# A change to a kernel

A Trainium2 kernel in raw Bass. Each change is traced through the code before it is run; then its result is given, and at the end why.

## The inputs

The reference program's inputs, by name, type and shape:

~~~text
x: float32 [4, 512, 256]
ctx_1024: float32 [4, 1024, 256]
L0_attn_Wq: float32 [256, 256]
L0_attn_bq: float32 [256]
L0_attn_Wk: float32 [256, 256]
L0_attn_bk: float32 [256]
L0_attn_Wv: float32 [256, 2048]
L0_attn_bv: float32 [2048]
L0_attn_gamma: float32 [256]
L0_attn_beta: float32 [256]
L0_xattn_Wq: float32 [256, 1024]
L0_xattn_Wk: float32 [256, 1024]
L0_xattn_Wv: float32 [256, 1024]
L0_xattn_Wo: float32 [1024, 256]
L0_ffn_router_w: float32 [8, 256]
L0_ffn_w1_w: float32 [8, 1024, 256]
L0_ffn_w1_b: float32 [8, 1024]
L0_ffn_w2_w: float32 [8, 256, 1024]
L0_ffn_w2_b: float32 [8, 256]
L0_ffn_wg_w: float32 [8, 1024, 256]
L0_ffn_wg_b: float32 [8, 1024]
L1_attn_W_qkv: float32 [256, 768]
L1_attn_qn_w: float32 [256]
L1_attn_kn_w: float32 [256]
L1_attn_W_out: float32 [256, 256]
L1_attn_b_out: float32 [256]
L1_xattn_Wv: float32 [16, 16]
L1_xattn_Wk: float32 [16, 16]
L1_xattn_Wq: float32 [16, 16]
L1_xattn_Wo: float32 [256, 256]
L1_xattn_bo: float32 [256]
L1_ffn_gate_w: float32 [16, 256]
L1_ffn_w_gate: float32 [16, 256, 128]
L1_ffn_w_up: float32 [16, 256, 128]
L1_ffn_w_down: float32 [16, 128, 256]
L1_ffn_sw_gate: float32 [256, 128]
L1_ffn_sw_up: float32 [256, 128]
L1_ffn_sw_down: float32 [128, 256]
~~~

## The kernel

This version passes the check below. Parts that the changes do not touch are left out, as marked.

~~~python
from contextlib import ExitStack
import numpy as np
import concourse.bass as bass
from concourse import mybir
F32 = mybir.dt.float32
F32R = mybir.dt.float32r
BF16 = mybir.dt.bfloat16
I32 = mybir.dt.int32
ALU = mybir.AluOpType
ACT = mybir.ActivationFunctionType
AX = mybir.AxisListType
P = 128
NT = 16
NB = 4
D = 256
S = 512
# ... lines 17 to 20 left out
NBLK = (2 * NT * P + 8 * (BLK - 1)) // BLK
NE = 16
# ... lines 23 to 25 left out
    def wait_ge(self, sem, n):
        if n > self.met.get(sem.name, 0):
            self.met[sem.name] = n
            self.e.wait_ge(sem, n)
class Turns:
    def __init__(self, banks):
        self.banks, self.order, self.at = banks, [], {}
    def add(self, *use):
        self.at[use] = len(self.order)
# ... lines 35 to 40 left out
def program(nc, a, out):
    with ExitStack() as ctx:
        def sem(name):
            return ctx.enter_context(nc.semaphore(name))
# ... lines 45 to 47 left out
        def stage_sems(c, k, tag, names, skip=0):
            first = kept + k % 2 * set_n + skip
            assert skip + len(names.split()) <= set_n
            return {n: c.enter_context(nc.semaphore(f"{tag}_{n}", first + i)) for i, n in enumerate(names.split())}
# ... lines 52 to 59 left out
        def sbuf(c, name, shape, dt=F32):
            return c.enter_context(nc.sbuf_tensor(name, shape, dt))
# ... lines 62 to 64 left out
        yr = [nc.dram_tensor(f"yr{i}", (4, S), F32, kind="Internal").ap() for i in range(2)]
# ... lines 66 to 155 left out
        def l0_attention(c, w_x, cT_x, ax):
# ... lines 157 to 164 left out
            xh = sbuf(c, "a_xh", [P, NT // 2, D])
            wv = sbuf(c, "a_wv", [P, 2, 8 * D])
# ... lines 167 to 173 left out
            E = [[sbuf(c, f"a_E0{j}", [P, S]) for j in range(2)], [ax["E0"], ax["E1"]]]
            C = [sbuf(c, "a_C0", [P, 16]), ax["C"]]
            R = [sbuf(c, "a_R0", [P, S]), ax["R"]]
            OT = [sbuf(c, "a_OT0", [P, 2, S]), ax["OT"]]
# ... lines 178 to 182 left out
            ob = one_bank[4]
            at = {
# ... lines 185 to 190 left out
            once = {(0, 0): [("v", 0, 0), ("tp0", 1, 0), ("tp0", 1, 1)], (0, 1): [("v", 1, 0)], (0, 3): [("prefetch", 0, 0)],
# ... lines 192 to 198 left out
            def side(u, t):
                if u < 0:
                    return first
                o = list(once.get((u, t), ()))
                for name, du, i in at[t]:
                    v = u + du
                    second = name in ("ot", "st", "nr", "tp") and v % 2 == 0
                    later = v == n - 1 and name in ("rec", "mul", "ot", "st", "nr", "tp")
                    if name == "pv" and 0 < u * T + t <= n * T:
                        o.append((name, u, t))
                    elif name != "pv" and 0 <= v < n and not (second or later):
                        o.append((name, v, i))
                return o
# ... lines 212 to 238 left out
            def scores(pe, u, t):
# ... lines 240 to 254 left out
            def values(pe, gt):
                v, kt = gt // T, gt % T
# ... lines 257 to 429 left out
                            pool.e.tensor_tensor(OT[v // 2 % 2][:, v % 2, :], E[v % 2][0][:], R[v % 2][:], ALU.mult).then_inc(s["mul"], 1)
# ... lines 431 to 469 left out
        def l0_cross(c, cT0, w0, ax, rt):
            n, T, NBK, scale = 32, 4, 3, 0.125
            s = stage_sems(c, 1, "x", "proj hi lo vm vc max red mq turn nm score exp pv add ev den dc rec mul ob res one pad aden adc arec adr arb amul aob ares rt mulq wh wl ch cl xh xl")
            wo = sbuf(c, "x_wo", [P, 8, D])
# ... lines 474 to 483 left out
            E = [ax["E1"], ax["E0"]]
            R = [sbuf(c, "x_R0", [P, S]), ax["R"]]
            OT = [sbuf(c, "x_OT0", [P, 2, S]), ax["OT"]]
# ... lines 487 to 497 left out
            ob = one_bank[4]
# ... lines 499 to 501 left out
            at = {
# ... lines 503 to 516 left out
            def side(u, t):
                o = list(before.get((u, t), ()))
                for name, du, i in at[t]:
                    v = u + du
                    first = name in ("ind", "mb", "kb", "cs", "qs") and v % 8
                    pair = name in ("wo", "res") and v % 2 == 0
                    last = name in ("st", "nr", "tp", "rt") and v % 8 != 7
                    ends = name == "pv" and not 0 <= u * T + t - 1 < n * T
                    if name == "pv" and not ends:
                        o.append((name, u, t))
                    elif name != "pv" and 0 <= v < n and not (first or pair or last):
                        o.append((name, v, i))
                return o
# ... lines 530 to 571 left out
            def scores(pe, u, t):
# ... lines 573 to 578 left out
                for i in range(2):
                    gt, kt = 2 * (u * T + t) + i, 2 * t + i
# ... lines 581 to 589 left out
            def values(pe, gs):
                v = gs // T
                for i in range(2):
                    gt, kt = 2 * gs + i, 2 * (gs % T) + i
# ... lines 594 to 600 left out
            def pe_prog(pe):
                begin(pe)
                for u, t in windows():
                    scores(pe, u, t)
                    for name, v, j in side(u, t):
# ... lines 606 to 631 left out
                        elif name == "v":
# ... lines 633 to 635 left out
                            for q in range(4):
                                kt = 4 * j + q
# ... lines 638 to 695 left out
            def act_prog(act):
# ... lines 697 to 699 left out
                for u, t in windows():
                    for i in range(2):
                        gt, kt = 2 * (u * T + t) + i, 2 * t + i
# ... lines 703 to 813 left out
                            dve.e.tensor_tensor(xv, ring.bank("wo", v, j).rearrange("p (t d) -> p t d", t=2), xv, ALU.add).then_inc(s["res"], 1)
# ... lines 815 to 839 left out
            def pool_prog(pool):
# ... lines 841 to 846 left out
                for u, t in windows():
                    for i in range(2):
                        gt, kt = 2 * (u * T + t) + i, 2 * t + i
# ... lines 850 to 855 left out
                    for name, v, j in side(u, t):
                        if name in ("ws", "cs", "qs") and v > 0:
                            low(pool, name, v, j)
                        elif name == "mul" and v < last_u:
                            pool.wait_ge(s["ev"], v + 1)
                            pool.wait_ge(s["rec"], 4 * (v + 1))
                            pool.wait_ge(s["ob"], 2 * (v // 2 - 1))
                            pool.e.tensor_tensor(OT[v // 2 % 2][:, v % 2, :], E[v % 2][:], R[v % 2][:], ALU.mult).then_inc(s["mul"], 1)
                        elif name == "st":
                            pool_rstd(pool, 8 + v // 8)
                        elif name == "amul":
                            pool.wait_ge(s["arb"], 16 * 4)
                            pool.e.tensor_tensor(ax["OT"][:, 1, :], ax["E0"][:], ax["R"][:], ALU.mult).then_inc(s["amul"], 1)
                        elif name == "ast":
                            pool_rstd(pool, 7)
            def sp_prog(sp):
# ... lines 872 to 875 left out
                sp.e.dma_start(ax["C"][:], yd[1].rearrange("h (a n) -> (h a) n", n=16)).then_inc(s["adc"], 16)
                for u, t in windows():
                    for name, v, j in side(u, t):
                        if name == "arec":
                            sp.wait_ge(s["arec"], 1)
                            sp.e.dma_start(yr[1].rearrange("h (a n) -> (h a) n", n=16), ax["C"][:]).then_inc(s["adr"], 16)
                            sp.wait_ge(s["adr"], 16)
                            for h in range(4):
                                sp.e.dma_start(ax["R"][32 * h:32 * h + 32, :], yr[1][h].partition_broadcast(32)).then_inc(s["arb"], 16)
                        elif name == "tp" and j == 1:
                            b = v // 8
                            sp.wait_ge(ln["nrm"], 4 * (9 + b))
                            sp.e.dma_start(xd.rearrange("(t p) d -> p t d", p=P)[:, 4 * b:4 * b + 4, :], x[:, 4 * b:4 * b + 4, :]).then_inc(mx["sc"], 16)
# ... lines 889 to 897 left out
            return pe_prog, act_prog, dve_prog, pool_prog, sp_prog
        def l1_cross(c, wy, nx):
            wo, bo, wqk, wv, part = wy["wo"], wy["bo"], wy["wqk"], wy["wv"], wy["part"]
# ... lines 901 to 907 stand in the diff
            V = [sbuf(c, f"y_V{i}", [P, 8, 8, 32]) for i in range(2)]
# ... lines 909 to 916 stand in the diff
            NMt = sbuf(c, "y_NM", [36, S], F32R)
            NM = [NMt[0:4, :], NMt[32:36, :]]
            ones = sbuf(c, "y_ones", [4, SX])
            M = sbuf(c, "y_M", [P, S])
            ring = Turns(one_bank[5:8])
            ob = one_bank[4]
# ... lines 923 to 957 stand in the diff
                        ring.add(name, v, i)
                    elif name == "tp":
                        ring.add("tp", 20 + v // 4, i)
            def take(pe, *use):
                prev = ring.before(*use)
                if prev is not None:
# ... lines 964 to 966 left out
                    elif name == "turn":
# ... lines 968 to 972 left out
                    elif name == "wo":
                        pe.wait_ge(s["res"], 4 * (v // 4) + i + 1)
                    elif name == "tp":
                        pe.wait_ge(ln["xt"], 4 * v + 2 * i + 2)
                    elif name == "gwt":
                        pe.wait_ge(s["gT"], 1)
# ... lines 979 to 984 stand in the diff
            def values(pe, gv):
                v, kt = gv // T, gv % T
                if kt == 0:
                    pe.wait_ge(s["ev"], v)
                    pe.wait_ge(s["vc"], 2 * (v // 2) + 2)
                    pe.wait_ge(s["one"], 2)
                for h in range(4):
                    pe.wait_ge(s["exp"], 2 * gv + h // 2 + 1)
                    m = pe.e.matmul(ob[32 * h:32 * h + 32, :], V[v // 2 % 2][:, kt, v % 2 * 4 + h, :],
                                    Pt[(2 * gv + h // 2) % 4][:, h % 2, :], start=kt == 0, stop=kt == T - 1)
                m.then_inc(s["pv"], 1)
            def scores(pe, gt, half):
# ... lines 997 to 1007 left out
            def pe_prog(pe):
                begin(pe)
                for u, t in windows():
                    gt = u * T + t
                    for name, v, j in side(u, t):
# ... lines 1013 to 1024 left out
                        elif name == "turn":
                            bank = take(pe, "turn", v, j)
                            pe.wait_ge(s["mq"], v + 1)
                            for qt in range(4):
                                m = pe.e.transpose(bank[0:4, qt * P:(qt + 1) * P], Mq[v % 2][:, qt, :], ident[:])
                            m.then_inc(s["turn"], 1)
                        elif name == "k":
# ... lines 1032 to 1034 left out
                            pe.e.matmul(bank, wqk[:, 1, v % 2, :], cT[hf][:, j * 512:(j + 1) * 512],
                                        start=True, stop=True).then_inc(s["proj"], 1)
                        elif name == "q":
                            bank = take(pe, "q", v, j)
                            pe.e.matmul(bank, wqk[:, 0, v % 2, :], xT[:, hf, b * S:(b + 1) * S], start=True, stop=True).then_inc(s["proj"], 1)
                        elif name == "v":
# ... lines 1041 to 1043 left out
                            for q in range(4):
                                kt = 4 * j + q
                                m = pe.e.matmul(bank[:, q * P:(q + 1) * P], cT[hf][:, kt * P:(kt + 1) * P], wv[:],
                                                start=True, stop=True)
# ... lines 1048 to 1057 stand in the diff
                        elif name == "gwt":
                            bank = take(pe, "gwt", v, j)
                            pe.wait_ge(s["gs"], 3)
                            for k in range(2):
                                m = pe.e.transpose(bank[:, k * NE:(k + 1) * NE], gw[:, k * P:(k + 1) * P], ident[0:NE, 0:NE])
                            m.then_inc(s["gtp"], 1)
                        elif name == "gate":
                            bank = take(pe, "gate", v, j)
                            pe.wait_ge(s["gT"], 1)
                            pe.wait_ge(ln["xt"], 4 * 23)
                            pe_gate(pe, s, 0, 12, bank)
            def act_prog(act):
                begin(act)
                for u, t in windows():
                    for name, v, j in side(u, t):
                        if name == "sc":
                            act.wait_ge(s["pv"], v - 1)
# ... lines 1075 to 1077 left out
                        elif name in ("k", "q"):
                            p = 3 * v + (j if name == "k" else 2)
                            r = slice(j * 512, j * 512 + 512)
# ... lines 1081 to 1086 left out
                        elif name == "v":
                            act.wait_ge(s["vm"], 2 * (v // 2) + j + 1)
                            act.wait_ge(s["pv"], 2 * T * (v // 2 - 1))
                            act.e.activation(V[v // 2 % 2][:, 4 * j:4 * j + 4, :, 0:16],
                                             ring.bank("v", v, j).rearrange("p (t h c) -> p t h c", t=4, h=8),
                                             ACT.Copy).then_inc(s["vc"], 1)
                        elif name == "turn":
                            act.wait_ge(s["turn"], v + 1)
                            act.wait_ge(s[f"row{v % 2}"], 16 * 5 * (v // 2))
# ... lines 1096 to 1102 stand in the diff
                            act_turn(act, 20 + v // 4, v // 4, j, ring.bank("tp", 20 + v // 4, j))
                        elif name == "gw":
                            act.wait_ge(nw["gw"], 16)
                            act.e.activation(nx["gsq"][0:NE, :], gw[:], ACT.Square, accum_out=gn[:, 0:1]).then_inc(s["gsq"], 1)
                            act.wait_ge(s["gsq"], 1)
# ... lines 1108 to 1110 left out
                        elif name == "gwt":
                            act.wait_ge(s["gtp"], 1)
                            act.e.activation(nx["gwT"][:], ring.bank("gwt", v, j)[:, 0:2 * NE].rearrange("p (k n) -> p k n", k=2),
                                             ACT.Copy).then_inc(s["gT"], 1)
                        elif name == "comb":
                            act_sigmoid(act, s, 0, 12)
            def dve_prog(dve):
                begin(dve)
                for u, t in windows():
                    for name, v, j in side(u, t):
# ... lines 1121 to 1126 left out
                        elif name == "mq":
                            dve.wait_ge(s["red"], 32 * (v + 1))
                            dve.wait_ge(s["turn"], v - 1)
                            dve.e.tensor_reduce(Mq[v % 2][:].rearrange("p q h -> p h q"), Mx[v % 2][:], AX.X,
                                                ALU.max).then_inc(s["mq"], 1)
                        elif name == "rec":
                            dve.wait_ge(s[f"dc{v % 2}"], 16 * (v // 2 + 1))
                            dve.e.reciprocal(C[v % 2][:], C[v % 2][:]).then_inc(s["rec"], 1)
                        elif name == "res":
                            xv = x[:, 4 * b + j, :]
                            dve.wait_ge(s["xb"], b + 1)
                            dve.wait_ge(s["ob"], 4 * b + j + 1)
                            dve.e.tensor_tensor(xv, ring.bank("wo", v, j)[:, 0:D], xv, ALU.add).then_inc(s["res"], 1)
                        elif name == "st":
                            dve.wait_ge(s["res"], 4 * b + j + 1)
# ... lines 1142 to 1144 left out
                        elif name == "gw":
                            dve.wait_ge(s["gpow"], 1)
                            dve.e.tensor_scalar(gn[:, 2:3], gn[:, 1:2], 1e-12, None, ALU.max).then_inc(s["gs"], 1)
                            dve.wait_ge(s["gs"], 1)
                            dve.e.reciprocal(gn[:, 3:4], gn[:, 2:3]).then_inc(s["gs"], 1)
                            dve.wait_ge(s["gs"], 2)
                            dve.e.tensor_scalar(gw[:], gw[:], gn[:, 3:4], None, ALU.mult).then_inc(s["gs"], 1)
                        elif name == "comb":
                            dve_gate(dve, s, 0, 12, ring.bank("gate", v, 0))
            def pool_prog(pool):
# ... lines 1155 to 1158 left out
                for u, t in windows():
                    for name, v, j in side(u, t):
                        if name == "xb":
                            b = v // 4
                            pool.wait_ge(yw["bo"], 16)
                            xv = x[:, 4 * b:4 * b + 4, :]
                            pool.e.tensor_tensor(xv, xv, bo[:].unsqueeze(1).broadcast_to([P, 4, D]), ALU.add).then_inc(s["xb"], 1)
                        elif name in ("k", "q"):
                            p = 3 * v + (j if name == "k" else 2)
                            r = slice(j * 512, j * 512 + 512)
# ... lines 1169 to 1171 left out
                            if name == "k":
                                pool.wait_ge(s["lo"], p)
                                pool.e.tensor_scalar(M[:], K[v % NBK][0][:, r].bitcast(F32), part[:, 0:1], None, ALU.mult).then_inc(s["part"], 1)
                                pool.wait_ge(s["part"], 2 * v + j + 1)
                                pool.e.tensor_tensor(K[v % NBK][1][:, r], F[p % 3][:], M[:], ALU.subtract).then_inc(s["lo"], 1)
                            else:
                                pool.e.tensor_tensor(Q[v % NBK][1][:], F[p % 3][:], Q[v % NBK][0][:].bitcast(F32),
# ... lines 1179 to 1187 stand in the diff
                            pool.wait_ge(g["half"], 1)
                            pool.wait_ge(s["gsq"], 1)
                            pool.e.tensor_tensor(gn[:, 1:2], gn[:, 0:1], ex[0:NE, 1, 0:1], ALU.pow).then_inc(s["gpow"], 1)
                        elif name == "comb":
                            pool_gate(pool, s, 0, 12)
            def sp_prog(sp):
                begin(sp, True)
                sp.e.dma_start(gw[:], a["n_gw"]).then_inc(nw["gw"], 16)
                for e_ in range(3):
                    sp.e.dma_start(nx["WG"][e_][:], a["n_w1"][e_]).then_inc(nw[f"wg{e_}"], 16)
                    sp.e.dma_start(nx["WD"][e_][:], a["n_w2"][e_]).then_inc(nw[f"wd{e_}"], 16)
                for u, t in windows():
                    for name, v, j in side(u, t):
                        if name == "turn":
# ... lines 1202 to 1206 left out
                                sp.e.dma_start(Q[v % NBK][1][32 * h + 16:32 * h + 17, :].bitcast(F32),
                                               NM[v % 2][h:h + 1, :].bitcast(F32)).then_inc(s[f"row{v % 2}"], 16)
                        elif name == "ev" and v < n - 1:
# ... lines 1210 to 1215 stand in the diff
                        elif name == "rec":
                            sp.wait_ge(s["rec"], v + 1)
# ... lines 1218 to 1226 stand in the diff
                            sp.wait_ge(s["proj"], 3 * v + 2)
                            sp.e.dma_start(cT[hf][:], a["ctxT"][v // 4 + 1][:, hf, :]).then_inc(yw[f"c{hf}"], 16)
            return pe_prog, act_prog, dve_prog, pool_prog, sp_prog
        def pe_gate(pe, s, t0, t1, bank):
            for t in range(t0, t1):
                for k in range(2):
                    m = pe.e.matmul(bank[:, (t - t0) * NE:(t - t0 + 1) * NE], xT[:, k, t * P:(t + 1) * P], nx["gwT"][:, k, :],
                                    start=k == 0, stop=k == 1)
            m.then_inc(s["rt"], 1)
        def act_squares(act, s, t0, first, last):
            for t in range(first, last):
                act.wait_ge(s["xsq"], t - t0)
                act.e.activation(nx["gsq"][:], x[:, t, :], ACT.Square, accum_out=nx["xss"][:, t:t + 1]).then_inc(s["xsq"], 1)
        def act_sigmoid(act, s, t0, t1):
            act.wait_ge(s["lg"], 1)
            act.e.activation(nx["sc"][:, t0:t1, :], nx["sc"][:, t0:t1, :], ACT.Exp, scale=-1.0).then_inc(s["sig"], 1)
        def pool_gate(pool, s, t0, t1):
            pool.wait_ge(g["half"], 1)
            pool.wait_ge(s["xsq"], t1 - t0)
            pool.e.tensor_tensor(nx["xr"][:, t0:t1], nx["xss"][:, t0:t1], ex[:, 1, t0:t1], ALU.pow).then_inc(s["xpow"], 1)
        def dve_gate(dve, s, t0, t1, bank):
            v, nr, n = dve.e, [0], t1 - t0
            xr, sc, sc2, v8, ssum, comb = (nx[w][:, t0:t1] for w in ("xr", "sc", "sc2", "v8", "ssum", "comb"))
            def then(r):
                r.then_inc(s["chain"], 1)
                nr[0] += 1
                dve.wait_ge(s["chain"], nr[0])
            dve.wait_ge(s["xpow"], 1)
            then(v.tensor_scalar(xr, xr, 1e-12, None, ALU.max))
            then(v.reciprocal(xr, xr))
            dve.wait_ge(s["rt"], 1)
            v.tensor_tensor(sc, bank[:, 0:n * NE].rearrange("p (t e) -> p t e", e=NE), wide(xr, NE), ALU.mult).then_inc(s["lg"], 1)
            dve.wait_ge(s["sig"], 1)
# ... lines 1260 to 1278 left out
        def l0_experts(c, wl, wy, rt, posi, gab):
# ... lines 1280 to 1295 left out
            gT = sbuf(c, "m_gT", [8, NT, P])
# ... lines 1297 to 1317 left out
            thr, earlier, turn = cst[:, 0:16], cst[:, 16:80].rearrange("p (e f) -> p e f", e=8), cst[:, 80:80 + NBLK]
# ... lines 1319 to 1438 left out
            def dve_prog(dve):
                enter(dve, 2)
                v, nr = dve.e, [0]
# ... lines 1442 to 1445 left out
                lg = rt["lg"]
                dve.wait_ge(mx["lg"], 4)
                then(v.tensor_reduce(red[:, 0, :], lg[:], AX.X, ALU.max))
                v.tensor_tensor(p8, lg[:], wide(red[:, 0, :], 8), ALU.subtract).then_inc(m["lg"], 1)
# ... lines 1450 to 1463 left out
                v.tensor_tensor(gates[:], M[:], p8, ALU.mult).then_inc(m["gate"], 1)
# ... lines 1465 to 1592 left out
        def l1_linear(c, wl, posi, gab):
            wqkv, wout, qkw, bo, bd = (wl[n] for n in ("w", "wo", "qkw", "bo", "bd"))
# ... lines 1595 to 1601 left out
            rec = sbuf(c, "l_rec", [P, 2, 2, 8])
# ... lines 1603 to 1793 left out
                            dve.e.tensor_scalar(v, v, rs[:, t, si:si + 1], 0.0, ALU.mult, ALU.max).then_inc(l["sc"], 1)
# ... lines 1795 to 1818 left out
                        dve.e.tensor_tensor(x[:, t, :], x[:, t, :], bo[:], ALU.add).then_inc(l["xb"], 1)
# ... lines 1820 to 1824 left out
            def pool_prog(pool):
                def gather(t):
                    if t >= 8:
                        pool.wait_ge(l["com"], 2 * (t - 8) + 2)
                    for i in range(2):
                        pool.e.indirect_dma_start(GA[t % 8][:, i, :], None, ys,
                                                  bass.IndirectOffsetOnAxis(ap=posi[:, t, i:i + 1], axis=0)).then_inc(mx[f"ga{t % 8}"], 16)
# ... lines 1832 to 1838 left out
                for w in work:
# ... lines 1840 to 1846 left out
                    elif w[0] == "qkv":
                        t = w[1]
                        pool.wait_ge(l["sq"], 2 * t + 2)
                        pool.e.tensor_scalar(rs[:, t, :], ss[:, t, :], 1.0 / D, 1e-6, ALU.mult, ALU.add).then_inc(l["eps"], 1)
# ... lines 1851 to 1860 left out
        def l1_experts(c, wy, nx):
            WG, WD, xss, comb, gwT = nx["WG"], nx["WD"], nx["xss"], nx["comb"], nx["gwT"]
            E, C, R, OT, wo = nx["E"], nx["C"], nx["R"], nx["OT"], wy["wo"]
            H = [sbuf(c, f"n_h{i}", [P, 512]) for i in range(3)]
# ... lines 1865 to 1871 stand in the diff
            steps += [(e_, nb) for e_ in range(2, NE + 1) for nb in range(NB)]
            def done(e_):
                return max(n for n, w in enumerate(steps) if w[0] == e_) + 1 if e_ >= 0 else 0
            def begin(e, clears=False):
                enter(e, 5, clears)
            def pe_prog(pe):
                begin(pe)
                def down(n):
# ... lines 1880 to 1882 left out
                    for i in range(2):
                        q = 2 * n + i
                        pe.wait_ge(s["acc"], 2 * (q - 1))
# ... lines 1886 to 1888 left out
                        r.then_inc(s["down"], 1)
                for n, (e_, nb) in enumerate(steps):
                    bank = T2[n % 2]
                    tok = slice(nb * S, (nb + 1) * S)
                    pe.wait_ge(s["h"], n - 1)
                    pe.wait_ge(s["wl"], e_ + 1)
                    pe.wait_ge(s["xl"], nb + 1)
# ... lines 1896 to 1900 left out
                    r.then_inc(s["up"], 1)
                    if n > 0:
                        down(n - 1)
                    if n == 1:
                        pe.wait_ge(s["mul"], 1)
# ... lines 1906 to 1914 stand in the diff
                            pe.wait_ge(s["res"], h + 1)
                            pe_turn(pe, 23, 3, h, A[h])
                    elif n == 4:
                        pe.wait_ge(ln["xt"], 4 * 24)
                        pe_gate(pe, s, 12, NT, A[0])
                down(len(steps) - 1)
            def act_prog(act):
                begin(act)
                def split_expert(e_):
                    act.wait_ge(nw[f"wg{e_ % 3}"], 16 * (e_ // 3 + 1))
                    act.wait_ge(s["up"], done(e_ - 2))
                    act.e.activation(WP[e_ % 2][0][:], WG[e_ % 3][:], ACT.Copy).then_inc(s["wh"], 1)
                def split_batch(nb):
                    tok = slice(nb * S, (nb + 1) * S)
                    act.e.activation(xp[0][:, :, tok], xT[:, :, tok], ACT.Copy).then_inc(s["xh"], 1)
# ... lines 1930 to 1934 left out
                for n, (e_, nb) in enumerate(steps):
                    act.wait_ge(s["up"], n + 1)
# ... lines 1937 to 1948 left out
            def dve_prog(dve):
# ... lines 1950 to 1954 left out
                    v.tensor_tensor(xp[1][:, :, tok], xT[:, :, tok], xp[0][:, :, tok].bitcast(F32), ALU.subtract).then_inc(s["xl"], 1)
                def down(n):
# ... lines 1957 to 1967 left out
                                v.tensor_tensor(x[:, t, :], src, x[:, t, :], ALU.add).then_inc(s["acc"], 1)
                    if e_ == NE:
                        dve.wait_ge(s["acc"], 4 * n + 4)
# ... lines 1971 to 1974 left out
                dve.wait_ge(s["dc"], 16)
                v.reciprocal(C[:], C[:]).then_inc(s["rec"], 1)
                for n, (e_, nb) in enumerate(steps):
                    dve.wait_ge(s["g"], n + 1)
                    dve.wait_ge(s["down"], 2 * (n - 2))
                    v.tensor_tensor(H[n % 3][:], T2[n % 2][:, 1, :], G[n % 2][:], ALU.mult).then_inc(s["h"], 1)
                    if n == 6:
                        dve.wait_ge(s["xsq"], 4)
                    if n > 0:
                        down(n - 1)
                    if n == 1:
                        for i in range(2):
                            xv = x[:, 12 + 2 * i:14 + 2 * i, :]
                            dve.wait_ge(s["ob"], i + 1)
                            v.tensor_tensor(xv, A[i].rearrange("p (t d) -> p t d", t=2), xv, ALU.add).then_inc(s["res"], 1)
                        dve.wait_ge(s["res"], 2)
# ... lines 1991 to 1997 left out
                    if steps[n] == (NE, nb) and nb > 0:
                        dve_norm(dve, 24 + nb - 1, nb - 1)
                down(len(steps) - 1)
                dve_norm(dve, 27, 3)
            def pool_prog(pool):
                begin(pool)
                def split_expert(e_):
                    pool.wait_ge(s["wh"], e_ + 1)
                    pool.wait_ge(s["up"], done(e_ - 2))
                    pool.e.tensor_tensor(WP[e_ % 2][1][:], WG[e_ % 3][:], WP[e_ % 2][0][:].bitcast(F32),
                                         ALU.subtract).then_inc(s["wl"], 1)
# ... lines 2009 to 2015 stand in the diff
                    split_expert(e_)
                for b in range(NB):
                    pool_rstd(pool, 24 + b)
# ... lines 2019 to 2031 stand in the diff
                    sp.wait_ge(s["down"], 2 * done(e_ - 3))
                    sp.e.dma_start(WD[e_ % 3][:], a["n_w2"][e_]).then_inc(nw[f"wd{e_ % 3}"], 16)
                outv = out.rearrange("b (i p) d -> p (b i) d", p=P)
# ... lines 2035 to 2039 left out
        xw = sems("xp", "w0 w1 c0 c1 wo rw ones ind cm mb kb")
        yw = sems("yp", "w c0 c1 bo xb")
        lw = sems("lp", "w b")
        mx = sems("mp", "sc lg xb0 xb1 xb2 ga0 ga1 ga2 ga3 ga4 ga5 ga6 ga7")
        nw = sems("np", "gw wg0 wg1 wg2 wd0 wd1 wd2")
        nx = {}
        rt = {"rw": sbuf(ctx, "m_rw", [P, 2, 8]), "lg": sbuf(ctx, "m_lg", [P, NT, 8])}
        stages = []
        with ExitStack() as c1:
            cT_x = sbuf(c1, "x_cT0", [P, 2, SX])
            w_x = sbuf(c1, "x_w", [P, 2, 3, P])
            ax = {n: sbuf(c1, f"ax_{n}", sh) for n, sh in (("E0", [P, S]), ("E1", [P, S]), ("C", [P, 16]), ("R", [P, S]), ("OT", [P, 2, S]))}
            with ExitStack() as c0:
                stages.append(l0_attention(c0, w_x, cT_x, ax))
# ... lines 2054 to 2060 stand in the diff
                                                             ("bo", [P, D]), ("bd", [P, P + 8]))}
                m = stage_sems(c2, 2, "m", "cst lg pe inv im idx chain M gate scan pm own pos posi gtp gT b2m b2x xtp xt up g u gelu h htp ht down y "
                                           "fb0 fb1 w0 w1 w2 v0 v1 ys0 ys1")
                posi = sbuf(c2, "m_posi", [P, NT, 2], I32)
                gab = sbuf(c2, "m_gab", [P, 2, NT])
                with ExitStack() as c0:
# ... lines 2067 to 2073 stand in the diff
            nx["WG"] = [sbuf(c1, f"n_wg{i}", [P, 2, 2, P]) for i in range(3)]
            nx["WD"] = [sbuf(c1, f"n_wd{i}", [P, D]) for i in range(3)]
            with ExitStack() as c0:
                stages.append(l1_cross(c0, wy, nx))
            with ExitStack() as c0:
                stages.append(l1_experts(c0, wy, nx))
        block = ctx.enter_context(nc.Block())
        @block.tensor
        def _(eng):
            pe = Seat(eng)
            for st in stages:
                st[0](pe)
        @block.scalar
        def _(eng):
            act = Seat(eng)
            for st in stages:
# ... lines 2090 to 2105 left out
def layouts(i):
    f = lambda n: np.asarray(i[n])
    kt = lambda w: np.ascontiguousarray(w.reshape(-1, P, w.shape[-1]).transpose(1, 0, 2))
    o = {"x": f("x").reshape(2048, D), "ident": np.eye(P, dtype=np.float32)}
    two = lambda v: v.reshape(2, P).T
# ... lines 2111 to 2119 left out
    up = lambda w: w.transpose(0, 2, 1).reshape(8, 2, P, 1024).transpose(0, 2, 1, 3)
# ... lines 2121 to 2123 left out
    o["m_cst"] = np.concatenate([np.arange(16) * BLK, np.tril(np.ones((8, 8)), -1).ravel(), np.arange(NBLK), np.arange(P)]).astype(np.float32)
    tile = np.repeat(np.arange(NT), 2)
    o["m_ptc"] = np.stack([np.stack([tile, np.full(2 * NT, p)], 1) for p in range(P)]).astype(np.float32)
    o["m_tri"] = np.stack([np.triu(np.ones((P, P), np.float32), 1), np.ones((P, P), np.float32)], 1)
    o["m_b2"] = f("L0_ffn_w2_b")
    o["l_w"], o["l_wo"] = kt(f("L1_attn_W_qkv")), kt(f("L1_attn_W_out"))
    o["l_qkw"] = np.concatenate([f("L1_attn_qn_w"), f("L1_attn_kn_w")])
    o["l_bo"] = f("L1_attn_b_out")
    eye8 = np.kron(np.eye(8, dtype=np.float32), np.ones((16, 1), np.float32))
    o["l_bd"] = np.concatenate([np.repeat(eye8, 16, 1), eye8], 1)
    blk = np.zeros((8, 16, 2, 8, 32), np.float32)
    wv = np.zeros((8, 16, 8, 16), np.float32)
    for h in range(8):
        for z, name in enumerate(("L1_xattn_Wq", "L1_xattn_Wk")):
            blk[h, :, z, h, 0:16] = blk[h, :, z, h, 16:32] = f(name).T
        wv[h, :, h, :] = f("L1_xattn_Wv").T
# ... lines 2140 to 2148 stand in the diff
    o["n_w1"] = np.stack([ex("L1_ffn_w_gate", "L1_ffn_sw_gate"), ex("L1_ffn_w_up", "L1_ffn_sw_up")], 3)
    o["n_w2"] = np.concatenate([f("L1_ffn_sw_down")[None], f("L1_ffn_w_down")], 0)
    return {k: np.ascontiguousarray(v) for k, v in o.items()}
def kernel(**inputs):
# ... lines 2153 to 2156 left out
    for name, v in layouts(inputs).items():
# ... lines 2158 to 2163 left out
~~~

## The check

Each version is built for the chip and then run in the instruction-level simulator with its race detector on. The run must end, and the outputs must be finite and agree with the reference within bounds. A version can fail by a data race, a semaphore race, a deadlock, NaN or inf, wrong values, a read of memory that it has not written, or a refusal by the build. The simulator fills memory that was never written with NaN and refuses most reads of bytes that still belong to an earlier tile.

## Change 1, to the kernel above

~~~diff
--- before.py
+++ after.py
@@ -901,7 +901,7 @@
             cT = [wy["c0"], wy["c1"]]
             n, T, NBK, scale = 16, 8, 3, 1.0 / 16
             s = stage_sems(c, 4, "y", "proj hi cf lo vm vc one ones part max red mq turn nm score exp pv ev rec mul ob res xb "
-                                      "row0 row1 den0 den1 dc0 dc1 dr0 dr1 rb0 rb1 gsq gpow gs gtp gT xsq xpow rt lg sig chain")
+                                      "row0 row1 oc0 oc1 den0 den1 dc0 dc1 dr0 dr1 rb0 rb1 gsq gpow gs gtp gT xsq xpow rt lg sig chain")
             K = [[sbuf(c, f"y_K{i}{j}", [P, SX], F32R) for j in range(2)] for i in range(NBK)]
             Q = [[sbuf(c, f"y_Q{i}{j}", [P, S], F32R) for j in range(2)] for i in range(NBK)]
             F = [sbuf(c, f"y_F{i}", [P, S]) for i in range(3)]
@@ -909,8 +909,8 @@
             Pt = [sbuf(c, f"y_P{i}", [P, 2, S]) for i in range(4)]
             E = [sbuf(c, "y_E0", [P, S]), nx["E"]]
             C = [sbuf(c, "y_C0", [P, 16]), nx["C"]]
-            R = [sbuf(c, "y_R0", [P, S]), nx["R"]]
-            OT = [sbuf(c, "y_OT0", [P, 4, S]), nx["OT"]]
+            R = nx["R"]
+            OT = [sbuf(c, "y_OT0", [P, 2, S]), nx["OT"]]
             gw, gn = nx["gw"], nx["gn"]
             Mx = [sbuf(c, f"y_Mx{i}", [P, 4, 4, 2]) for i in range(2)]
             Mq = [sbuf(c, f"y_Mq{i}", [P, 4, 4]) for i in range(2)]
@@ -923,35 +923,34 @@
             def maxima(t):
                 j = 4 * ((t + 3) % T)
                 return [("max", 2 if t > 4 else 1, j + i) for i in range(4)]
-            beside = {0: [("k", 2, 0)], 1: [("k", 2, 1)], 2: [("q", 2, 0)], 3: [("v", 2, 0), ("wo", -2, 0)], 4: [("v", 2, 1), ("wo", -2, 1)],
-                      5: [("wo", -2, 2)], 6: [("wo", -2, 3)], 7: []}
-            behind = {0: [("ev", -1, 0), ("xb", 0, 0)], 1: [("nr", -3, 0)], 2: [("nr", -3, 1)], 3: [("rec", -1, 0), ("res", -2, 0), ("nr", -3, 2)],
-                      4: [("res", -2, 1), ("st", -2, 0), ("nr", -3, 3), ("tp", -3, 0)],
-                      5: [("turn", 1, 0), ("mul", -1, 0), ("res", -2, 2), ("st", -2, 1)],
-                      6: [("res", -2, 3), ("st", -2, 2), ("tp", -3, 1)], 7: [("st", -2, 3)]}
-            at = {t: [*([("mq", 1, 0)] if t == 5 else []), ("sc", 0, 0), *maxima(t)[:2], ("sc", 0, 1), *maxima(t)[2:3], *beside[t],
-                      ("pv", 0, t), *maxima(t)[3:], *behind[t]] for t in range(T)}
+            beside = {0: [("k", 2, 0)], 1: [("k", 2, 1)], 2: [("q", 2, 0)], 3: [("v", 2, 0), ("wo", -2, 0), ("res", -2, 0)],
+                      4: [("v", 2, 1), ("wo", -2, 1), ("res", -2, 1)], 5: [("turn", 1, 0), ("wo", -2, 2), ("res", -2, 2)],
+                      6: [("wo", -2, 3), ("res", -2, 3)], 7: []}
+            behind = {0: [("ev", -1, 0), ("xb", 0, 0)], 1: [("nr", -3, 0)], 2: [("nr", -3, 1)], 3: [("rec", -1, 0), ("nr", -3, 2)],
+                      4: [("st", -2, 0), ("nr", -3, 3), ("tp", -3, 0)], 5: [("mul", -1, 0), ("st", -2, 1)],
+                      6: [("st", -2, 2), ("tp", -3, 1)], 7: [("st", -2, 3)]}
             def windows():
                 return [(u, t) for u in range(-3, n) for t in range(T)] + [(n, 0)]
             gate = {0: [("gw", n - 1, 0)], 1: [("squares", n - 1, 0), ("gwt", n - 1, 0)], 2: [("squares", n - 1, 1), ("gate", n - 1, 0)],
                     3: [("squares", n - 1, 2)], 4: [("squares", n - 1, 3)], 5: [("comb", n - 1, 0)]}
-            def side(u, t):
+            def live(u, t, items):
                 o = []
-                for name, du, i in at[t]:
+                for name, du, i in items:
                     v = u + du
-                    if name == "pv" and 0 <= u * T + t - 1 < n * T:
-                        o.append((name, u, t))
-                        continue
-                    if name == "sc" and 0 <= u < n and t < T:
-                        o.append((name, u * T + t, i))
-                        continue
-                    once = name == "v" and v % 2 or name in ("pv", "sc")
+                    once = name == "v" and v % 2
                     last = name in ("wo", "res", "st", "nr", "tp") and v % 4 != 3
                     first = name == "xb" and v % 4
                     later = v == n - 1 and name in ("rec", "mul", "wo", "res", "st", "nr", "tp")
                     if 0 <= v < n and not (once or last or first or later):
                         o.append((name, v, i))
-                return o + (gate.get(t, []) if u == n - 1 else [])
+                return o
+            def side(u, t):
+                scores = [("sc", u * T + t, i) for i in range(2) if 0 <= u < n and t < T]
+                mx, mid = live(u, t, maxima(t)), live(u, t, beside[t])
+                pv = [("pv", u, t)] if 0 <= u * T + t - 1 < n * T else []
+                k = 2 if mid else 3
+                return [*live(u, t, [("mq", 1, 0)] if t == 5 else []), *scores[:1], *mx[:2], *scores[1:], *mx[2:k], *mid, *pv, *mx[k:],
+                        *live(u, t, behind[t]), *(gate.get(t, []) if u == n - 1 else [])]
             for u, t in windows():
                 for name, v, i in side(u, t):
                     if name in ("max", "turn", "k", "q", "v", "wo", "gwt", "gate"):
@@ -979,6 +978,8 @@
                 return ring.bank(*use)
             def max_of(j):
                 return j // 8, j // 4 % 2, (2, 3, 0, 1)[j % 4]
+            def rows(v, h):
+                return slice(64 * (v % 2) + 16 * h, 64 * (v % 2) + 16 * h + 16)
             def begin(e, clears=False):
                 enter(e, 4, clears)
                 e.wait_ge(ln["xt"], 4 * 20)
@@ -1048,10 +1049,10 @@
                             m.then_inc(s["vm"], 1)
                         elif name == "wo":
                             bank = take(pe, "wo", v, j)
-                            pe.wait_ge(s["mul"], v + 1)
-                            for kk in range(4):
+                            pe.wait_ge(s["mul"], 2 * (b + 1))
+                            for kk in range(2):
                                 m = pe.e.matmul(bank[:, 0:D], OT[b % 2][:, kk, j * P:(j + 1) * P], wo[:, kk, :],
-                                                start=kk == 0, stop=kk == 3)
+                                                start=kk == 0, stop=kk == 1)
                             m.then_inc(s["ob"], 1)
                         elif name == "tp":
                             pe_turn(pe, 20 + b, b, j, take(pe, "tp", 20 + b, j))
@@ -1096,7 +1097,7 @@
                             act.e.activation(NM[v % 2], ring.bank("turn", v, 0)[0:4, :], ACT.Copy, scale=-1.0).then_inc(s["nm"], 1)
                         elif name == "ev":
                             act.wait_ge(s["pv"], T * (v + 1))
-                            act.wait_ge(s["mul"], v - 1)
+                            act.wait_ge(s[f"oc{v % 2}"], 16 * 4 * (v // 2))
                             act.wait_ge(s[f"den{v % 2}"], 16 * (v // 2))
                             act.e.activation(E[v % 2][:], ob, ACT.Copy).then_inc(s["ev"], 1)
                         elif name == "tp":
@@ -1179,9 +1180,10 @@
                                                      ALU.subtract).then_inc(s["lo"], 1)
                         elif name == "mul":
                             pool.wait_ge(s[f"rb{v % 2}"], 16 * 4 * (v // 2 + 1))
-                            pool.wait_ge(s["ev"], v + 1)
-                            pool.wait_ge(s["ob"], 4 * (v // 4 - 1))
-                            pool.e.tensor_tensor(OT[v // 4 % 2][:, v % 4, :], E[v % 2][:], R[v % 2][:], ALU.mult).then_inc(s["mul"], 1)
+                            pool.wait_ge(s[f"oc{v % 2}"], 16 * 4 * (v // 2 + 1))
+                            if v % 2:
+                                o = OT[v // 4 % 2][:, v // 2 % 2, :]
+                                pool.e.tensor_tensor(o, o, R[:], ALU.mult).then_inc(s["mul"], 1)
                         elif name == "st" and j == 3:
                             pool_rstd(pool, 20 + v // 4)
                         elif name == "gw":
@@ -1210,6 +1212,10 @@
                             sp.wait_ge(s["ev"], v + 1)
                             sp.wait_ge(s[f"dc{v % 2}"], 16 * (v // 2))
                             sp.e.dma_start(yd[v % 2], E[v % 2][16:P:32, :]).then_inc(s[f"den{v % 2}"], 16)
+                            sp.wait_ge(s["ob"], 4 * (v // 4 - 1))
+                            for h in range(4):
+                                sp.e.dma_start(OT[v // 4 % 2][rows(v, h), v // 2 % 2, :],
+                                               E[v % 2][32 * h:32 * h + 16, :]).then_inc(s[f"oc{v % 2}"], 16)
                             sp.wait_ge(s[f"den{v % 2}"], 16 * (v // 2 + 1))
                             sp.wait_ge(s[f"dr{v % 2}"], 16 * (v // 2))
                             sp.e.dma_start(C[v % 2][:], yd[v % 2].rearrange("h (a n) -> (h a) n", n=16)).then_inc(s[f"dc{v % 2}"], 16)
@@ -1218,9 +1224,9 @@
                             sp.wait_ge(s[f"rb{v % 2}"], 16 * 4 * (v // 2))
                             sp.e.dma_start(yr[v % 2].rearrange("h (a n) -> (h a) n", n=16), C[v % 2][:]).then_inc(s[f"dr{v % 2}"], 16)
                             sp.wait_ge(s[f"dr{v % 2}"], 16 * (v // 2 + 1))
-                            sp.wait_ge(s["mul"], v - 1)
+                            sp.wait_ge(s["mul"], v // 2)
                             for h in range(4):
-                                sp.e.dma_start(R[v % 2][32 * h:32 * h + 32, :], yr[v % 2][h].partition_broadcast(32)).then_inc(s[f"rb{v % 2}"], 16)
+                                sp.e.dma_start(R[rows(v, h), :], yr[v % 2][h].partition_broadcast(16)).then_inc(s[f"rb{v % 2}"], 16)
                         elif name == "k" and j == 1 and v % 4 in (1, 3) and v // 4 + 1 < NB:
                             hf = v // 2 % 2
                             sp.wait_ge(s["vm"], 2 * (v // 2) + 2)
@@ -1865,7 +1871,7 @@
             G = [sbuf(c, f"n_g{i}", [P, 512]) for i in range(2)]
             xp = [sbuf(c, f"n_xp{i}", [P, 2, NT * P], F32R) for i in range(2)]
             WP = [[sbuf(c, f"n_wp{i}{j}", [P, 2, 2, P], F32R) for j in range(2)] for i in range(2)]
-            s = stage_sems(c, 5, "n", "xsq xpow rt lg sig chain den dc rec dr rb mul ob res wh wl xh xl up g h down acc o")
+            s = stage_sems(c, 5, "n", "xsq xpow rt lg sig chain den oc dc rec dr rb mul ob res wh wl xh xl up g h down acc o")
             A, V2 = one_bank[0:2], one_bank[6:8]
             T2 = [PS[:, 2:4, :], PS[:, 4:6, :]]
             steps = [(e_, nb) for e_ in range(2) for nb in range(3)] + [(e_, 3) for e_ in range(2)]
@@ -1906,9 +1912,9 @@
                         for i in range(2):
                             for j in range(2):
                                 qt = 2 * i + j
-                                for kk in range(4):
+                                for kk in range(2):
                                     r = pe.e.matmul(A[i][:, j * D:(j + 1) * D], OT[:, kk, qt * P:(qt + 1) * P], wo[:, kk, :],
-                                                    start=kk == 0, stop=kk == 3)
+                                                    start=kk == 0, stop=kk == 1)
                             r.then_inc(s["ob"], 1)
                     elif n == 3:
                         for h in range(2):
@@ -2009,7 +2015,8 @@
                 split_expert(0)
                 split_expert(1)
                 pool.wait_ge(s["rb"], 16 * 4)
-                pool.e.tensor_tensor(OT[:, 3, :], E[:], R[:], ALU.mult).then_inc(s["mul"], 1)
+                pool.wait_ge(s["oc"], 16 * 4)
+                pool.e.tensor_tensor(OT[:, 1, :], OT[:, 1, :], R[:], ALU.mult).then_inc(s["mul"], 1)
                 pool_rstd(pool, 23)
                 pool_gate(pool, s, 12, NT)
                 for e_ in range(2, NE + 1):
@@ -2019,13 +2026,15 @@
             def sp_prog(sp):
                 begin(sp, True)
                 sp.e.dma_start(yd[1], E[16:P:32, :]).then_inc(s["den"], 16)
+                for h in range(4):
+                    sp.e.dma_start(OT[64 + 16 * h:80 + 16 * h, 1, :], E[32 * h:32 * h + 16, :]).then_inc(s["oc"], 16)
                 sp.wait_ge(s["den"], 16)
                 sp.e.dma_start(C[:], yd[1].rearrange("h (a n) -> (h a) n", n=16)).then_inc(s["dc"], 16)
                 sp.wait_ge(s["rec"], 1)
                 sp.e.dma_start(yr[1].rearrange("h (a n) -> (h a) n", n=16), C[:]).then_inc(s["dr"], 16)
                 sp.wait_ge(s["dr"], 16)
                 for h in range(4):
-                    sp.e.dma_start(R[32 * h:32 * h + 32, :], yr[1][h].partition_broadcast(32)).then_inc(s["rb"], 16)
+                    sp.e.dma_start(R[64 + 16 * h:80 + 16 * h, :], yr[1][h].partition_broadcast(16)).then_inc(s["rb"], 16)
                 for e_ in range(3, NE + 1):
                     sp.wait_ge(s["wl"], e_ - 2)
                     sp.e.dma_start(WG[e_ % 3][:], a["n_w1"][e_]).then_inc(nw[f"wg{e_ % 3}"], 16)
@@ -2054,7 +2063,7 @@
             with ExitStack() as c0:
                 stages.append(l0_cross(c0, cT_x, w_x, ax, rt))
         with ExitStack() as c1:
-            wy = {n: sbuf(c1, f"y_{n}", sh) for n, sh in (("wo", [P, 4, D]), ("bo", [P, D]), ("wqk", [P, 2, 2, P]), ("wv", [P, P]), ("part", [P, 1]),
+            wy = {n: sbuf(c1, f"y_{n}", sh) for n, sh in (("wo", [P, 2, D]), ("bo", [P, D]), ("wqk", [P, 2, 2, P]), ("wv", [P, P]), ("part", [P, 1]),
                                                          ("c0", [P, SX]), ("c1", [P, SX]))}
             with ExitStack() as c2:
                 wl = {n: sbuf(c2, f"l_{n}", sh) for n, sh in (("w", [P, 2, 768]), ("wo", [P, 2, D]), ("qkw", [P, 512]),
@@ -2067,7 +2076,7 @@
                     stages.append(l0_experts(c0, wl, wy, rt, posi, gab))
                 with ExitStack() as c0:
                     stages.append(l1_linear(c0, wl, posi, gab))
-            for n, sh in (("E", [P, S]), ("C", [P, 16]), ("R", [P, S]), ("OT", [P, 4, S]), ("gw", [NE, D]), ("gn", [NE, 4]), ("gsq", [P, D]),
+            for n, sh in (("E", [P, S]), ("C", [P, 16]), ("R", [P, S]), ("OT", [P, 2, S]), ("gw", [NE, D]), ("gn", [NE, 4]), ("gsq", [P, D]),
                           ("gwT", [P, 2, NE]), ("xss", [P, NT]), ("xr", [P, NT]), ("sc", [P, NT, NE]), ("sc2", [P, NT, NE]),
                           ("v8", [P, NT, 8]), ("ssum", [P, NT]), ("comb", [P, NT, NE])):
                 nx[n] = sbuf(c1, f"n_{n}", sh)
@@ -2140,9 +2149,7 @@
     o["y_wqk"] = blk.reshape(P, 2, 2, P)
     o["y_wv"] = wv.reshape(P, P)
     o["y_part"] = (np.arange(P) % 32 >= 16).astype(np.float32).reshape(P, 1)
-    wo = np.zeros((16, 32, D), np.float32)
-    wo[:, 0:16, :] = f("L1_xattn_Wo").T.reshape(16, 16, D)
-    o["y_wo"] = kt(wo.reshape(512, D))
+    o["y_wo"] = kt(f("L1_xattn_Wo").T)
     o["y_bo"] = f("L1_xattn_bo")
     o["n_gw"] = f("L1_ffn_gate_w")
     ex = lambda w, s: np.concatenate([f(s)[None], f(w)], 0).reshape(17, 2, P, P).transpose(0, 2, 1, 3)
~~~

### Trace

1. The diff, in order.
 - `y` semaphores: adds `oc0 oc1`.
 - `R` becomes one tile, `nx["R"]`; `OT` goes from 4 to 2 slabs.
 - `at`, `beside`, `behind`, `side`: `turn` and `res` move ahead of `pv`, and the third `max` may move behind it; this sets the ring of banks 5 to 7.
 - New `rows(v, h)`, 16 partitions each.
 - PE `wo`: `mul` threshold `2 * (b + 1)`, two `kk` terms.
 - ACT `ev`: waits on `oc` instead of `mul`.
 - Pool `mul`: in place on OT, for odd v only.
 - SP `ev`: four copies E to OT. SP `rec`: broadcasts over 16 rows, with `mul` threshold `v // 2`.
 - `l1_experts`: the same for v=15, with a new semaphore `oc`.
 - `y_wo` loses its padding in tile and layout; `n_OT` shrinks.

2. Does packed OT match packed `y_wo`? Head block v%4 with head h and element d is channel 64*(v%4)+16h+d. The copy puts it in slab `v // 2 % 2`, row 64*(v%2)+16h+d. For v=6, h=3, d=5 that is slab 1, row 53, channel 128+53 = 181, and 64*2+48+5 = 181. `kt` of the [256, D] weight puts channel 181 in slab 1, row 53. The `kk` loop of 2 covers 256 channels. The source rows `32 * h:32 * h + 16` are the value half, since V columns 0:16 hold values and `den` takes row 16 of each 32. The values agree.

3. Are all 128 rows of R and OT written before `pool.e.tensor_tensor(o, o, R[:], ALU.mult)`? For v=1, rows(1,h) are 64..127, and rows(0,h) are 0..63. Pool waits `rb0`>=64 and `oc0`>=64 at item v=0, although it multiplies nothing there, then `rb1` and `oc1`>=64 at v=1. Middle, v=9: `rb1`, `oc1`>=320, after `rb0`, `oc0`>=320 at v=8. Both halves of both operands are covered. Output and input have the same access pattern, and all operands are fp32 SBUF, which Pool may use.

4. Can single-buffered R be overwritten under a reader? SP `rec` waits `mul`>=v//2. For v=2 it is 1, the multiply of pair (0,1). For v=3 it is 1 again, and the upper rows were last read by that same multiply. For v=14 it is 7, which is the multiply at v=13. No reader is left behind. Progress: `rec` v=2 runs at window (3,3), while `mul` v=1 runs at (2,5), fed by `rec` v=1 at (2,3) and `ev` v=1 at (2,0). Every producer is earlier.

5. Is OT free when SP copies into it? The wait is `ob`>=4*(v//4-1). For v=8 it is 4, the four `wo` groups of batch 0, and OT[0] was batch 0's. For v=12 it is 8, batch 1. Those groups read both slabs after `mul`>=2*(b+1), so the old multiply is ordered as well. PE for batch 0 waits 2, and the multiplies at v=1 and v=3 give 2. The wait for v=8 stands at window (9,0) and batch 0's `wo` at u=5, so it cannot close a loop.

6. E: Pool no longer reads it. Its readers are the `den` copy and the `oc` copies. ACT `ev` v waits `oc{v%2}`>=64*(v//2) and `den`>=16*(v//2). At v=2 that is 64 and 16; at v=15 it is 448 and 112, from odd v up to 13. The Trainium skill's DMA page says only the full increment means that the data landed, and warns about transfers in flight sharing a semaphore. All four copies of one v share `oc`, but every wait asks for the full 64, and the next group is issued after `ev`>=v+1, which itself followed ACT's wait on the previous group. No partial count can meet a wait.

7. Does the handover of batch 3 hold? `later` drops `rec` and `mul` for v=15, and SP `ev` has `v < n - 1`. Experts copies E into OT[64..127, 1], where slab 15//2%2 = 1 and OT[1] is `nx["OT"]`. Rows 0..63 are v=14's, and Pool waited `oc0` and `rb0`>=512 at item v=14. R rows 64..127 are rewritten after SP saw `mul`>=7. Pool then waits `rb`>=64 and `oc`>=64, and PE waits `mul`>=1. Could PE read slab 0 before the multiply at v=13? That multiply leads to SP's `mul`>=7, then v=14's broadcast, then Pool's `rb0` wait, then Pool's new `mul`, then PE. The chain is complete. E for v=15 is read after `begin`, whose body `enter` is left out; the `den` copy beside it reads the same E at the same point.

8. Can the new order deadlock? All engines walk the same list, so it cannot deadlock if each wait aims at an earlier item. At t=5, `mq` (v=u+1) stands first; its last maxima j=28..31 come at t=4; `turn` follows. Ring uses release at the same item: `max` on `red`, `tp` on `xt`, `turn` by ACT. `wo` releases on `res`, now right behind it. `st` j=0 at t=4 needs `res` j=0 at t=3, and `st` j=3 at t=7 needs `res` j=3 at t=6. `mul` v=3 at (4,5) precedes `wo` at (5,3). All of these aim backwards.

9. Does `side` keep every item? With `mid` present, `mx[2:2]` is empty and `mx[2:]` follows `pv`; without it, `mx[2:3]` then `mx[3:]`. All four maxima appear once. First trip u=-3: maxima at t=5 have v=-1, so none. At u=-2, `k` v=0 appears and `max` v=0 at t=5. At (16,0), u*T+t-1 = 127 < 128 emits `pv`, then `ev` v=15. The local names `mx` and `scores` hide the outer dict and function inside `side` only. After `gate` at (15,2) no ring use follows, so its bank is not retaken. Scores gt waits `pv`>=gt-1, and `pv` for gt-2 is a window back. Nothing is lost or doubled.

10. New operands: DMA starts at partitions 16h and 64+16h, and `partition_broadcast(16)` meets a 16-row target. SBUF falls. Semaphores: the `y` set grows from 44 names to 46; `n` has about 28. The `assert` compares with `set_n`, whose definition is left out. Of the printed lists, `x` has 39 and `m` 38, so `y` is the largest seen. The printed lines do not settle this bound, and it stays a residual risk.

11. Weighed: no value, order or memory fault follows from the printed lines. The riskiest new access is the in-place multiply over rows filled by two separate v, and `pool.wait_ge(s[f"oc{v % 2}"], 16 * 4 * (v // 2 + 1))`, run for even v too, closes it; its twin in experts closes through `oc` and step 7's chain. The unseen `set_n` is the main remaining doubt. The forecast is that it passes.

Verdict before the run: it passes the check (chance of passing: 83 in 100).

### Result

The version passed the check. It also gave the right result on a Trainium2 chip.

## Why change 1 passed

A near version failed with a data race:

~~~text
RaceCondition: Serialization hazard (Pool instruction with Q7 core 4 reading SBUF partitions 64-79 then Pool instruction with Q7 core 0 reading SBUF partitions 64-79): the earlier instruction is Pool instruction #627 and engine Pool is only synchronized with Pool instructions through #625 when the current instruction issues; two Q7 cores both reading, or both writing, the same 16 SBUF partitions at the same time can corrupt data and hang the Pool engine (seen on trn2 hardware). Make the Pool engine wait for the earlier instruction's completion before it issues the current one.
Earlier instruction:
[cut]
~~~

From that version to this one (the hunks that bear on the fault; 2 others are left out):

~~~diff
--- before.py
+++ after.py
@@ -979,6 +979,6 @@
             def max_of(j):
                 return j // 8, j // 4 % 2, (2, 3, 0, 1)[j % 4]
-            def rows(v, h=None):
-                return slice(64 * (v % 2), 64 * (v % 2) + 64) if h is None else slice(64 * (v % 2) + 16 * h, 64 * (v % 2) + 16 * h + 16)
+            def rows(v, h):
+                return slice(64 * (v % 2) + 16 * h, 64 * (v % 2) + 16 * h + 16)
             def begin(e, clears=False):
                 enter(e, 4, clears)
@@ -1182,6 +1182,7 @@
                             pool.wait_ge(s[f"rb{v % 2}"], 16 * 4 * (v // 2 + 1))
                             pool.wait_ge(s[f"oc{v % 2}"], 16 * 4 * (v // 2 + 1))
-                            o = OT[v // 4 % 2][rows(v), v // 2 % 2, :]
-                            pool.e.tensor_tensor(o, o, R[rows(v), :], ALU.mult).then_inc(s["mul"], 1)
+                            if v % 2:
+                                o = OT[v // 4 % 2][:, v // 2 % 2, :]
+                                pool.e.tensor_tensor(o, o, R[:], ALU.mult).then_inc(s["mul"], 1)
                         elif name == "st" and j == 3:
                             pool_rstd(pool, 20 + v // 4)
@@ -2016,5 +2017,5 @@
                 pool.wait_ge(s["rb"], 16 * 4)
                 pool.wait_ge(s["oc"], 16 * 4)
-                pool.e.tensor_tensor(OT[64:P, 1, :], OT[64:P, 1, :], R[64:P, :], ALU.mult).then_inc(s["mul"], 1)
+                pool.e.tensor_tensor(OT[:, 1, :], OT[:, 1, :], R[:], ALU.mult).then_inc(s["mul"], 1)
                 pool_rstd(pool, 23)
                 pool_gate(pool, s, 12, NT)
~~~

The place most easily broken is the Pool multiply over packed heads. An odd v owns rows 64 to 127, so a multiply of that block alone would start at partition 64.

The near version did this with `o = OT[v // 4 % 2][rows(v), v // 2 % 2, :]` and `R[rows(v), :]`, and with `OT[64:P, 1, :]` in the experts. Q7 cores are counted from the operand's start, so core 0 then reads partitions 64-79. In an instruction starting at 0, core 4 reads them. The message gives that pair: #627 with core 4, then core 0, while Pool was synchronized only through #625. Which multiply came second is cut; likely an odd-v one.

This version multiplies only under `if v % 2:` over `OT[v // 4 % 2][:, v // 2 % 2, :]` and `R[:]`, and the experts use `OT[:, 1, :]`. Each starts at 0, so core 4 serves 64-79 here as in the printed neighbouring Pool instructions. The original multiply, `E[v % 2][:], R[v % 2][:]`, also started at 0.

The deciding rule comes from the message. The Trainium skill's GPSIMD page adds that consecutive Pool instructions are no barrier between cores. The `rb` and `oc` waits, run for even v too, make both halves ready.

The trace in hindsight. Steps 3 and 7 are right that both halves of OT and R are filled before each full-height multiply, but that alone does not rule out the Q7 core hazard. Step 10 is false where it says "`n` has about 28"; the new list has 25 names. Its 44, 46, 39 and 38 recount correctly. The trace never tested the Q7 core map: step 3 checked only that Pool may use the operands, and step 10 looked at start partitions only for the DMAs, so the near version's risk stayed unexamined. Step 10's doubt over the left-out `set_n` is settled by the pass. Step 7 leaned on the left-out `enter`, and step 8 on left-out lines of `take`.

To carry over. When a change packs data into partition blocks, compare the start partition of each Pool compute operand with its Pool neighbours: a full-height operand that starts at 0 and one that starts at 64 put different Q7 cores on the same 16 partitions, which, where both read or both write them, needs a completion wait or an explicit drain between them.
